# First full version of the embedding lookup, pairwise bilinear interaction and three-layer MLP, as a hand-synchronised five-engine pipeline

A Trainium2 kernel in raw Bass, reviewed for correctness before it was run.

## The reference

~~~python
import numpy as np
import jax
import jax.numpy as jnp
def _softmax(x, axis=-1):
    return jax.nn.softmax(x, axis=axis)
def _gelu(x):
    return jax.nn.gelu(x, approximate=True)
def _silu(x):
    return jax.nn.silu(x)
def _sigmoid(x):
    return jax.nn.sigmoid(x)
def _layernorm(x, axis=-1, eps=1e-05):
    m = jnp.mean(x, axis=axis, keepdims=True)
    v = jnp.var(x, axis=axis, keepdims=True)
    return (x - m) / jnp.sqrt(v + eps)
def _scatter_add(tgt, idx, src, axis=0):
    return tgt.at[idx].add(src)
def _segment_sum(src, seg, n):
    return jax.ops.segment_sum(src, seg, n)
kernel_name = 'mk_dlrm_tower_d1_rec_r8_303dd6'
def setup_inputs(seed: int=0):
    np.random.seed(seed)
    _w = jnp.asarray
    def _rec_inputs():
        import jax
        import jax.numpy as jnp
        _tk = jax.random.key(seed)
        dense_ctx = jax.random.normal(jax.random.fold_in(_tk, 190), (1024, 16), jnp.float32)
        ids = jnp.stack([jax.random.randint(jax.random.fold_in(_tk, 200 + f), (1024,), 0, v, jnp.int32) for f, v in enumerate([12500, 125000, 1000, 12500, 12500, 125000, 12500, 125000, 1000, 1000, 1000, 1000, 1250, 1000, 1250, 12500, 1250, 1000, 12500, 1250, 12500, 12500, 1250, 1000, 1250, 1250, 1000, 1000, 1000, 1000, 1000, 1000])], axis=1)
        tbl_0 = 0.05 * jax.random.normal(jax.random.fold_in(_tk, 500 + 0), (12500, 64), jnp.float32)
        tbl_1 = 0.05 * jax.random.normal(jax.random.fold_in(_tk, 500 + 1), (125000, 64), jnp.float32)
        tbl_2 = 0.05 * jax.random.normal(jax.random.fold_in(_tk, 500 + 2), (1000, 64), jnp.float32)
        tbl_3 = 0.05 * jax.random.normal(jax.random.fold_in(_tk, 500 + 3), (12500, 64), jnp.float32)
        tbl_4 = 0.05 * jax.random.normal(jax.random.fold_in(_tk, 500 + 4), (12500, 64), jnp.float32)
        tbl_5 = 0.05 * jax.random.normal(jax.random.fold_in(_tk, 500 + 5), (125000, 64), jnp.float32)
        tbl_6 = 0.05 * jax.random.normal(jax.random.fold_in(_tk, 500 + 6), (12500, 64), jnp.float32)
        tbl_7 = 0.05 * jax.random.normal(jax.random.fold_in(_tk, 500 + 7), (125000, 64), jnp.float32)
        tbl_8 = 0.05 * jax.random.normal(jax.random.fold_in(_tk, 500 + 8), (1000, 64), jnp.float32)
        tbl_9 = 0.05 * jax.random.normal(jax.random.fold_in(_tk, 500 + 9), (1000, 64), jnp.float32)
        tbl_10 = 0.05 * jax.random.normal(jax.random.fold_in(_tk, 500 + 10), (1000, 64), jnp.float32)
        tbl_11 = 0.05 * jax.random.normal(jax.random.fold_in(_tk, 500 + 11), (1000, 64), jnp.float32)
        tbl_12 = 0.05 * jax.random.normal(jax.random.fold_in(_tk, 500 + 12), (1250, 64), jnp.float32)
        tbl_13 = 0.05 * jax.random.normal(jax.random.fold_in(_tk, 500 + 13), (1000, 64), jnp.float32)
        tbl_14 = 0.05 * jax.random.normal(jax.random.fold_in(_tk, 500 + 14), (1250, 64), jnp.float32)
        tbl_15 = 0.05 * jax.random.normal(jax.random.fold_in(_tk, 500 + 15), (12500, 64), jnp.float32)
        tbl_16 = 0.05 * jax.random.normal(jax.random.fold_in(_tk, 500 + 16), (1250, 64), jnp.float32)
        tbl_17 = 0.05 * jax.random.normal(jax.random.fold_in(_tk, 500 + 17), (1000, 64), jnp.float32)
        tbl_18 = 0.05 * jax.random.normal(jax.random.fold_in(_tk, 500 + 18), (12500, 64), jnp.float32)
        tbl_19 = 0.05 * jax.random.normal(jax.random.fold_in(_tk, 500 + 19), (1250, 64), jnp.float32)
        tbl_20 = 0.05 * jax.random.normal(jax.random.fold_in(_tk, 500 + 20), (12500, 64), jnp.float32)
        tbl_21 = 0.05 * jax.random.normal(jax.random.fold_in(_tk, 500 + 21), (12500, 64), jnp.float32)
        tbl_22 = 0.05 * jax.random.normal(jax.random.fold_in(_tk, 500 + 22), (1250, 64), jnp.float32)
        tbl_23 = 0.05 * jax.random.normal(jax.random.fold_in(_tk, 500 + 23), (1000, 64), jnp.float32)
        tbl_24 = 0.05 * jax.random.normal(jax.random.fold_in(_tk, 500 + 24), (1250, 64), jnp.float32)
        tbl_25 = 0.05 * jax.random.normal(jax.random.fold_in(_tk, 500 + 25), (1250, 64), jnp.float32)
        tbl_26 = 0.05 * jax.random.normal(jax.random.fold_in(_tk, 500 + 26), (1000, 64), jnp.float32)
        tbl_27 = 0.05 * jax.random.normal(jax.random.fold_in(_tk, 500 + 27), (1000, 64), jnp.float32)
        tbl_28 = 0.05 * jax.random.normal(jax.random.fold_in(_tk, 500 + 28), (1000, 64), jnp.float32)
        tbl_29 = 0.05 * jax.random.normal(jax.random.fold_in(_tk, 500 + 29), (1000, 64), jnp.float32)
        tbl_30 = 0.05 * jax.random.normal(jax.random.fold_in(_tk, 500 + 30), (1000, 64), jnp.float32)
        tbl_31 = 0.05 * jax.random.normal(jax.random.fold_in(_tk, 500 + 31), (1000, 64), jnp.float32)
        _rk = jax.random.fold_in(_tk, 7)
        W_top1 = 0.0441942 * jax.random.normal(jax.random.fold_in(_tk, 801), (512, 512), jnp.float32)
        W_top2 = 0.0441942 * jax.random.normal(jax.random.fold_in(_tk, 802), (512, 256), jnp.float32)
        W_top3 = 0.0625 * jax.random.normal(jax.random.fold_in(_tk, 803), (256, 1), jnp.float32)
        b_top1 = jnp.zeros((512,), jnp.float32)
        b_top2 = jnp.zeros((256,), jnp.float32)
        return (dense_ctx, ids, tbl_0, tbl_1, tbl_2, tbl_3, tbl_4, tbl_5, tbl_6, tbl_7, tbl_8, tbl_9, tbl_10, tbl_11, tbl_12, tbl_13, tbl_14, tbl_15, tbl_16, tbl_17, tbl_18, tbl_19, tbl_20, tbl_21, tbl_22, tbl_23, tbl_24, tbl_25, tbl_26, tbl_27, tbl_28, tbl_29, tbl_30, tbl_31, W_top1, b_top1, W_top2, b_top2, W_top3)
    dense_ctx, ids, tbl_0, tbl_1, tbl_2, tbl_3, tbl_4, tbl_5, tbl_6, tbl_7, tbl_8, tbl_9, tbl_10, tbl_11, tbl_12, tbl_13, tbl_14, tbl_15, tbl_16, tbl_17, tbl_18, tbl_19, tbl_20, tbl_21, tbl_22, tbl_23, tbl_24, tbl_25, tbl_26, tbl_27, tbl_28, tbl_29, tbl_30, tbl_31, W_top1, b_top1, W_top2, b_top2, W_top3 = _rec_inputs()
    def _L0_rec_setup():
        import jax, jax.numpy as jnp
        import numpy as np
        B = 256
        NUM_FIELDS = 32
        EMBED = 64
        P = NUM_FIELDS * (NUM_FIELDS - 1) // 2
        _ROW, _COL = np.triu_indices(NUM_FIELDS, k=1)
        ROW_IDX = jnp.asarray(_ROW, dtype=jnp.int32)
        COL_IDX = jnp.asarray(_COL, dtype=jnp.int32)
        key = jax.random.key(seed)
        k1, k2 = jax.random.split(key)
        emb_inputs = jax.random.normal(k1, (B, NUM_FIELDS, EMBED), dtype=jnp.float32)
        fan_in = P * EMBED
        fan_out = EMBED
        std = float(np.sqrt(2.0 / (fan_in + fan_out)))
        kernel = jax.random.normal(k2, (EMBED, P, EMBED), dtype=jnp.float32) * std
        return {'emb_inputs': emb_inputs, 'kernel': kernel}
    _L0_rec_all = _L0_rec_setup()
    _L0_rec_in = {k: v for k, v in _L0_rec_all.items() if k in ('kernel',)}
    del _L0_rec_all
    return {'dense_ctx': dense_ctx, 'ids': ids, 'tbl_0': tbl_0, 'tbl_1': tbl_1, 'tbl_2': tbl_2, 'tbl_3': tbl_3, 'tbl_4': tbl_4, 'tbl_5': tbl_5, 'tbl_6': tbl_6, 'tbl_7': tbl_7, 'tbl_8': tbl_8, 'tbl_9': tbl_9, 'tbl_10': tbl_10, 'tbl_11': tbl_11, 'tbl_12': tbl_12, 'tbl_13': tbl_13, 'tbl_14': tbl_14, 'tbl_15': tbl_15, 'tbl_16': tbl_16, 'tbl_17': tbl_17, 'tbl_18': tbl_18, 'tbl_19': tbl_19, 'tbl_20': tbl_20, 'tbl_21': tbl_21, 'tbl_22': tbl_22, 'tbl_23': tbl_23, 'tbl_24': tbl_24, 'tbl_25': tbl_25, 'tbl_26': tbl_26, 'tbl_27': tbl_27, 'tbl_28': tbl_28, 'tbl_29': tbl_29, 'tbl_30': tbl_30, 'tbl_31': tbl_31, 'W_top1': W_top1, 'b_top1': b_top1, 'W_top2': W_top2, 'b_top2': b_top2, 'W_top3': W_top3, 'L0_rec_kernel': _L0_rec_in['kernel']}
def reference(dense_ctx, ids, tbl_0, tbl_1, tbl_2, tbl_3, tbl_4, tbl_5, tbl_6, tbl_7, tbl_8, tbl_9, tbl_10, tbl_11, tbl_12, tbl_13, tbl_14, tbl_15, tbl_16, tbl_17, tbl_18, tbl_19, tbl_20, tbl_21, tbl_22, tbl_23, tbl_24, tbl_25, tbl_26, tbl_27, tbl_28, tbl_29, tbl_30, tbl_31, W_top1, b_top1, W_top2, b_top2, W_top3, L0_rec_kernel):
    import jax
    import jax.numpy as jnp
    def _L0_rec_ref(emb_inputs, kernel):
        import jax, jax.numpy as jnp
        import numpy as np
        B = 256
        NUM_FIELDS = 32
        EMBED = 64
        P = NUM_FIELDS * (NUM_FIELDS - 1) // 2
        _ROW, _COL = np.triu_indices(NUM_FIELDS, k=1)
        ROW_IDX = jnp.asarray(_ROW, dtype=jnp.int32)
        COL_IDX = jnp.asarray(_COL, dtype=jnp.int32)
        p = emb_inputs[:, ROW_IDX]
        q = emb_inputs[:, COL_IDX]
        return jnp.einsum('bne,hne,bnh->bn', p, kernel, q)
    e = jnp.stack([tbl_0[ids[:, 0]], tbl_1[ids[:, 1]], tbl_2[ids[:, 2]], tbl_3[ids[:, 3]], tbl_4[ids[:, 4]], tbl_5[ids[:, 5]], tbl_6[ids[:, 6]], tbl_7[ids[:, 7]], tbl_8[ids[:, 8]], tbl_9[ids[:, 9]], tbl_10[ids[:, 10]], tbl_11[ids[:, 11]], tbl_12[ids[:, 12]], tbl_13[ids[:, 13]], tbl_14[ids[:, 14]], tbl_15[ids[:, 15]], tbl_16[ids[:, 16]], tbl_17[ids[:, 17]], tbl_18[ids[:, 18]], tbl_19[ids[:, 19]], tbl_20[ids[:, 20]], tbl_21[ids[:, 21]], tbl_22[ids[:, 22]], tbl_23[ids[:, 23]], tbl_24[ids[:, 24]], tbl_25[ids[:, 25]], tbl_26[ids[:, 26]], tbl_27[ids[:, 27]], tbl_28[ids[:, 28]], tbl_29[ids[:, 29]], tbl_30[ids[:, 30]], tbl_31[ids[:, 31]]], axis=1)
    z = _L0_rec_ref(e, L0_rec_kernel)
    z = z.reshape(z.shape[0], -1)
    h = jnp.concatenate([z, dense_ctx], axis=1)
    h = jnp.maximum(h @ W_top1 + b_top1, 0.0)
    h = jnp.maximum(h @ W_top2 + b_top2, 0.0)
    y = h @ W_top3
    return y
_drawn_inputs = setup_inputs
def setup_inputs(seed=0):
    import zlib
    import numpy as np
    out = dict(_drawn_inputs(seed))
    spreads = {'b_top1': (0.0, 0.1), 'b_top2': (0.0, 0.1)}
    factors = {'tbl_0': 8.0,
     'tbl_1': 8.0,
     'tbl_2': 8.0,
     'tbl_3': 8.0,
     'tbl_4': 8.0,
     'tbl_5': 8.0,
     'tbl_6': 8.0,
     'tbl_7': 8.0,
     'tbl_8': 8.0,
     'tbl_9': 8.0,
     'tbl_10': 8.0,
     'tbl_11': 8.0,
     'tbl_12': 8.0,
     'tbl_13': 8.0,
     'tbl_14': 8.0,
     'tbl_15': 8.0,
     'tbl_16': 8.0,
     'tbl_17': 8.0,
     'tbl_18': 8.0,
     'tbl_19': 8.0,
     'tbl_20': 8.0,
     'tbl_21': 8.0,
     'tbl_22': 8.0,
     'tbl_23': 8.0,
     'tbl_24': 8.0,
     'tbl_25': 8.0,
     'tbl_26': 8.0,
     'tbl_27': 8.0,
     'tbl_28': 8.0,
     'tbl_29': 8.0,
     'tbl_30': 8.0,
     'tbl_31': 8.0,
     'L0_rec_kernel': 8.0}
    for name, (base, spread) in spreads.items():
        noise = np.random.default_rng([zlib.crc32(name.encode()), seed]).standard_normal(out[name].shape)
        drawn = base * np.exp(spread * noise) if base else spread * noise
        out[name] = jnp.asarray(drawn.astype(out[name].dtype))
    for name, factor in factors.items():
        out[name] = (out[name] * factor).astype(out[name].dtype)
    return out
~~~

## The kernel

A first version; none has passed the check yet.

The kernel gathers 32 embeddings per row, transposes them on the PE, and splits them and the interaction weights into float32r high and low parts, so that two fast matmuls per piece of a block reach near-fp32 accuracy. VectorE multiplies each U block by the partner embeddings, and VectorE and ScalarE share the row sums. The MLP of the previous batch tile is interleaved into the current one. Counting semaphores, prepared three field groups ahead, keep all five engines busy over eight tiles.

~~~python
from contextlib import ExitStack
import numpy as np
import concourse.bass as bass
from concourse import mybir
F32 = mybir.dt.float32
F32R = mybir.dt.float32r
I32 = mybir.dt.int32
ALU = mybir.AluOpType
ACT = mybir.ActivationFunctionType
AX_X = mybir.AxisListType.X
P = 128
FIELDS = 32
EMBED = 64
BATCH = 1024
DENSE = 16
HID1, HID2 = 512, 256
TILES = BATCH // P
PAIRS = FIELDS * (FIELDS - 1) // 2
BANK = 8
FULL = 2 * BANK
GROUP = 4
GROUPS = FIELDS // GROUP
AHEAD = 3
DSLOTS = AHEAD + 1
CHUNK = BANK
CHUNKS = PAIRS // CHUNK
KSLOTS = 4
USLOTS = 3
K_AHEAD = 3
def pair(j, i):
    return j * (j - 1) // 2 + i
def plan_blocks():
    groups = []
    for g in range(GROUPS):
        blocks = []
        for j in range(GROUP * g, GROUP * g + GROUP):
            if j == 0:
                continue
            if j > FULL:
                blocks += [[(j, 0, FULL)], [(j, FULL, j - FULL)]]
            elif blocks and sum(n for _, _, n in blocks[-1]) + j <= FULL:
                blocks[-1].append((j, 0, j))
            else:
                blocks.append([(j, 0, j)])
        groups.append(blocks)
    return groups
GROUP_BLOCKS = plan_blocks()
BLOCKS = [b for g in GROUP_BLOCKS for b in g]
NB = len(BLOCKS)
FIRST = [sum(len(b) for b in GROUP_BLOCKS[:g]) for g in range(GROUPS + 1)]
WIDTH = [sum(n for _, _, n in b) for b in BLOCKS]
START = [sum(WIDTH[:k]) for k in range(NB + 1)]
FULLS = [k for k in range(NB) if WIDTH[k] == FULL]
ON_ACT = set(FULLS[1:13])
NA = len(ON_ACT)
NV = NB - NA
A_INDEX = {k: n for n, k in enumerate(sorted(ON_ACT))}
V_INDEX = {k: n for n, k in enumerate(k for k in range(NB) if k not in ON_ACT)}
assert NB % USLOTS == 0 and NA % 2 == 0 and NV % 2 == 0
MLP_AT = {3: 0, 4: 1, 5: 2, 6: 3}
def chunks_for(k):
    return -(-START[min(k, NB - 1) + 1] // CHUNK)
def build(nc, ids, tables, k_pairs, dense, w1, b1, w2, b2, w3, ident, out):
    with ExitStack() as ctx:
        def sb(name, shape, dt=F32):
            return ctx.enter_context(nc.sbuf_tensor(name, shape, dt))
        def sem(name):
            return ctx.enter_context(nc.semaphore(name))
        k_split = sb("k_split", [P, PAIRS * EMBED], F32R)
        k_raw = sb("k_raw", [EMBED, KSLOTS, CHUNK * EMBED])
        emb = [sb(f"emb{u}", [P, FIELDS * EMBED]) for u in range(2)]
        split_t = sb("split_t", [P, 2, GROUP // 2, 2, P], F32R)
        twice_t = sb("twice_t", [P, DSLOTS, GROUP // 2, 2, 2, P], F32R)
        prod_v = sb("prod_v", [P, 2, FULL * EMBED])
        prod_a = sb("prod_a", [P, 2, FULL * EMBED])
        h0 = [sb(f"h0_{u}", [P, 512]) for u in range(2)]
        h0_t = sb("h0_t", [P, 4, P])
        h1_t = sb("h1_t", [P, 4, P])
        h2_t = sb("h2_t", [P, 2, P])
        y_row = sb("y_row", [1, P])
        w1_sb = sb("w1_sb", [P, 4, HID1])
        w2_sb = sb("w2_sb", [P, 4, HID2])
        w3_sb = sb("w3_sb", [P, 2])
        b1_sb = sb("b1_sb", [P, 4])
        b2_sb = sb("b2_sb", [P, 2])
        id_sb = sb("id_sb", [P, P])
        ids_all = sb("ids_all", [P, TILES, FIELDS], I32)
        ids_now = [sb(f"ids_now{u}", [P, FIELDS], I32) for u in range(2)]
        u_ps = [ctx.enter_context(nc.psum_tensor(f"u_ps{s}", [P, FULL * EMBED], F32)) for s in range(USLOTS)]
        t_ps = ctx.enter_context(nc.psum_tensor("t_ps", [P, 2, GROUP // 2, P], F32))
        mlp_ps = ctx.enter_context(nc.psum_tensor("mlp_ps", [P, 4, P], F32))
        ids_loaded = sem("ids_loaded")
        ids_copied = sem("ids_copied")
        id_loaded = sem("id_loaded")
        weights_loaded = sem("weights_loaded")
        dense_loaded = [sem(f"dense_loaded{u}") for u in range(2)]
        gathered = [[sem(f"gathered{u}_{g}") for g in range(GROUPS)] for u in range(2)]
        k_loaded = [sem(f"k_loaded{s}") for s in range(KSLOTS)]
        k_hi_done = sem("k_hi_done")
        k_lo_done = sem("k_lo_done")
        transposed = sem("transposed")
        hi_done = sem("hi_done")
        lo_done = sem("lo_done")
        doubled = [sem(f"doubled{s}") for s in range(DSLOTS)]
        u_ready = sem("u_ready")
        multiplied = sem("multiplied")
        summed_v = sem("summed_v")
        summed_a = sem("summed_a")
        mlp_mm = sem("mlp_mm")
        mlp_out = sem("mlp_out")
        stored = sem("stored")
        block = ctx.enter_context(nc.Block())
        @block.gpsimd
        def _(pool):
            pool.wait_ge(ids_loaded, 16)
            def tile(t, u):
                nc.gpsimd.tensor_copy(ids_now[u][:], ids_all[:, t, :]).then_inc(ids_copied, 1)
                pool.wait_ge(ids_copied, t + 1)
                for f in range(FIELDS):
                    nc.gpsimd.indirect_dma_start(
                        emb[u][:, f * EMBED:(f + 1) * EMBED], None, tables[f],
                        bass.IndirectOffsetOnAxis(ap=ids_now[u][:, f:f + 1], axis=0),
                    ).then_inc(gathered[u][f // GROUP], 16)
            tile(0, 0)
            tile(1, 1)
            with pool.Fori(1, TILES // 2) as it:
                for u in range(2):
                    t = 2 * it + u
                    pool.wait_ge(multiplied, (t - 1) * NB)
                    tile(t, u)
        @block.sync
        def _(sp):
            sp.dma_start(ids_all[:], ids.rearrange("(t p) f -> p t f", p=P)).then_inc(ids_loaded, 16)
            sp.dma_start(id_sb[:], ident).then_inc(id_loaded, 16)
            def double(t, g):
                sp.wait_ge(lo_done, t * GROUPS + g + 1)
                for parity in range(2):
                    for half in range(2):
                        sp.dma_start(
                            twice_t[half * EMBED:(half + 1) * EMBED, g % DSLOTS, :, parity].bitcast(F32),
                            split_t[parity * EMBED:(parity + 1) * EMBED, g % 2].bitcast(F32),
                        ).then_inc(doubled[g % DSLOTS], 16)
            def load_dense(t, u):
                sp.dma_start(h0[u][:, PAIRS:], dense[bass.ts(t, P), :]).then_inc(dense_loaded[u], 16)
            def tile(t, u, last=False):
                for g in range(GROUPS):
                    ahead = g + AHEAD
                    if g >= 1:
                        sp.wait_ge(u_ready, t * NB + FIRST[g])
                    if ahead < GROUPS:
                        double(t, ahead)
                    elif not last:
                        double(t + 1, ahead - GROUPS)
                    if g == 0:
                        continue
                    if g == 1:
                        load_dense(t, u)
            for g in range(AHEAD):
                double(0, g)
            sp.dma_start(w1_sb[:], w1.rearrange("(c p) n -> p c n", p=P)).then_inc(weights_loaded, 16)
            sp.dma_start(w2_sb[:], w2.rearrange("(c p) n -> p c n", p=P)).then_inc(weights_loaded, 16)
            sp.dma_start(w3_sb[:], w3).then_inc(weights_loaded, 16)
            sp.dma_start(b1_sb[:], b1).then_inc(weights_loaded, 16)
            sp.dma_start(b2_sb[:], b2).then_inc(weights_loaded, 16)
            tile(0, 0)
            with sp.Fori(1, TILES - 1, 2) as t1:
                for d in range(2):
                    t = t1 + d
                    sp.wait_ge(u_ready, t * NB)
                    tile(t, (1 + d) % 2)
            sp.wait_ge(u_ready, (TILES - 1) * NB)
            tile(TILES - 1, (TILES - 1) % 2, last=True)
            sp.wait_ge(stored, 16 * TILES)
        @block.scalar
        def _(act):
            act.sem_inc(mlp_out, 1)
            def load_k(c):
                act.dma_start(
                    k_raw[:, c % KSLOTS], k_pairs[:, c * CHUNK * EMBED:(c + 1) * CHUNK * EMBED],
                ).then_inc(k_loaded[c % KSLOTS], 16)
            k_next = [0]
            def round_k(upto):
                while k_next[0] < min(upto, CHUNKS):
                    c = k_next[0]
                    act.wait_ge(k_loaded[c % KSLOTS], 16 * (c // KSLOTS + 1))
                    nc.scalar.activation(
                        k_split[0:EMBED, c * CHUNK * EMBED:(c + 1) * CHUNK * EMBED], k_raw[:, c % KSLOTS], ACT.Copy,
                    ).then_inc(k_hi_done, 1)
                    if c >= 1 and c - 1 + KSLOTS < CHUNKS:
                        act.wait_ge(k_lo_done, c)
                        load_k(c - 1 + KSLOTS)
                    k_next[0] += 1
            def round_group(t, g, reused=True):
                act.wait_ge(transposed, t * GROUPS + g + 1)
                if reused:
                    before = g - 2 if g >= 2 else g - 2 + GROUPS
                    turn = (t if g >= 2 else t - 1) * (GROUPS // DSLOTS) + before // DSLOTS
                    act.wait_ge(doubled[before % DSLOTS], 64 * (turn + 1))
                nc.scalar.activation(split_t[:, g % 2, :, 0], t_ps[:, g % 2], ACT.Copy).then_inc(hi_done, 1)
            def sum_block(t, u, k):
                act.wait_ge(multiplied, t * NB + k + 1)
                s = A_INDEX[k] % 2
                for n in range(WIDTH[k]):
                    product = prod_a[:, s, n * EMBED:(n + 1) * EMBED]
                    last = nc.scalar.activation(product, product, ACT.Copy,
                                                accum_out=h0[u][:, START[k] + n:START[k] + n + 1])
                last.then_inc(summed_a, 1)
            def mlp_step(t, step):
                act.wait_ge(mlp_mm, 4 * t + step + 1)
                if step == 0:
                    last = nc.scalar.activation(h0_t[:], mlp_ps[:], ACT.Copy)
                elif step == 1:
                    for m in range(4):
                        last = nc.scalar.activation(h1_t[:, m], mlp_ps[:, m], ACT.Relu, bias=b1_sb[:, m:m + 1])
                elif step == 2:
                    for m in range(2):
                        last = nc.scalar.activation(h2_t[:, m], mlp_ps[:, m], ACT.Relu, bias=b2_sb[:, m:m + 1])
                else:
                    act.wait_ge(stored, 16 * t)
                    last = nc.scalar.activation(y_row[:], mlp_ps[0:1, 0], ACT.Copy)
                last.then_inc(mlp_out, 1)
                if step == 3:
                    act.wait_ge(mlp_out, 4 * t + 5)
                    act.dma_start(out[:, bass.ts(t, P)], y_row[:]).then_inc(stored, 16)
            def tile(t, u, first=False, last=False):
                for g in range(GROUPS):
                    if first:
                        round_k(chunks_for(FIRST[g] + K_AHEAD))
                    if g + AHEAD < GROUPS:
                        round_group(t, g + AHEAD)
                    elif not last:
                        round_group(t + 1, g + AHEAD - GROUPS)
                    if not first and g in MLP_AT:
                        mlp_step(t - 1, MLP_AT[g])
                    for k in range(FIRST[g], FIRST[g + 1]):
                        if first:
                            round_k(chunks_for(k + K_AHEAD + 1))
                        if k in ON_ACT:
                            sum_block(t, u, k)
            for c in range(KSLOTS):
                load_k(c)
            round_k(chunks_for(0))
            for g in range(AHEAD):
                round_group(0, g, reused=g >= 2)
            act.wait_ge(weights_loaded, 80)
            tile(0, 0, first=True)
            with act.Fori(1, TILES - 1, 2) as t1:
                for d in range(2):
                    tile(t1 + d, (1 + d) % 2)
            tile(TILES - 1, (TILES - 1) % 2, last=True)
            for step in range(4):
                mlp_step(TILES - 1, step)
        @block.vector
        def _(dve):
            k_next = [0]
            def split_k(upto):
                while k_next[0] < min(upto, CHUNKS):
                    c = k_next[0]
                    cols = slice(c * CHUNK * EMBED, (c + 1) * CHUNK * EMBED)
                    dve.wait_ge(k_hi_done, c + 1)
                    nc.vector.tensor_tensor(k_split[EMBED:P, cols], k_raw[:, c % KSLOTS],
                                            k_split[0:EMBED, cols].bitcast(F32), ALU.subtract).then_inc(k_lo_done, 1)
                    k_next[0] += 1
            def split_group(t, g):
                dve.wait_ge(hi_done, t * GROUPS + g + 1)
                nc.vector.tensor_tensor(split_t[:, g % 2, :, 1], t_ps[:, g % 2],
                                        split_t[:, g % 2, :, 0].bitcast(F32), ALU.subtract).then_inc(lo_done, 1)
            def multiply(t, u, k):
                dve.wait_ge(u_ready, t * NB + k + 1)
                if k in ON_ACT:
                    a = A_INDEX[k]
                    if a >= 2 or not isinstance(t, int) or t > 0:
                        dve.wait_ge(summed_a, t * NA + a - 1)
                    product = prod_a[:, a % 2]
                else:
                    product = prod_v[:, V_INDEX[k] % 2]
                at = 0
                for j, i, n in BLOCKS[k]:
                    cols = slice(at * EMBED, (at + n) * EMBED)
                    last = nc.vector.tensor_tensor(product[:, cols], u_ps[k % USLOTS][:, cols],
                                                   emb[u][:, i * EMBED:(i + n) * EMBED], ALU.mult)
                    at += n
                last.then_inc(multiplied, 1)
            def sum_block(t, u, k):
                dve.wait_ge(multiplied, t * NB + k + 1)
                product = prod_v[:, V_INDEX[k] % 2, 0:WIDTH[k] * EMBED]
                nc.vector.tensor_reduce(h0[u][:, START[k]:START[k] + WIDTH[k]],
                                        product.rearrange("p (n e) -> p n e", e=EMBED), AX_X, ALU.add,
                                        ).then_inc(summed_v, 1)
            def tile(t, u, first=False, last=False):
                pending = None
                for g in range(GROUPS):
                    for k in range(FIRST[g], FIRST[g + 1]):
                        if first:
                            split_k(chunks_for(k + K_AHEAD))
                        if k == FIRST[g + 1] - 1:
                            if g + AHEAD < GROUPS:
                                split_group(t, g + AHEAD)
                            elif not last:
                                split_group(t + 1, g + AHEAD - GROUPS)
                        multiply(t, u, k)
                        if pending is not None:
                            sum_block(t, u, pending)
                            pending = None
                        if k not in ON_ACT:
                            pending = k
                if pending is not None:
                    sum_block(t, u, pending)
            split_k(chunks_for(0))
            for g in range(AHEAD):
                split_group(0, g)
            tile(0, 0, first=True)
            with dve.Fori(1, TILES - 1, 2) as t1:
                for d in range(2):
                    tile(t1 + d, (1 + d) % 2)
            tile(TILES - 1, (TILES - 1) % 2, last=True)
        @block.tensor
        def _(pe):
            def transpose_group(t, g, u, reused=True):
                turn = (t // 2 if isinstance(t, int) else (t - u) // 2) + 1
                pe.wait_ge(gathered[u][g], 16 * GROUP * turn)
                if reused:
                    pe.wait_ge(lo_done, t * GROUPS + g - 1)
                for m in range(GROUP // 2):
                    f = GROUP * g + 2 * m
                    last = nc.tensor.transpose(t_ps[:, g % 2, m], emb[u][:, f * EMBED:(f + 2) * EMBED], id_sb[:])
                last.then_inc(transposed, 1)
            def block_u(t, k):
                if k >= USLOTS or not isinstance(t, int) or t > 0:
                    pe.wait_ge(multiplied, t * NB + k + 1 - USLOTS)
                at = 0
                for j, i, n in BLOCKS[k]:
                    slot = j // GROUP % DSLOTS
                    done = 0
                    while done < n:
                        m = min(n - done, BANK - (at + done) % BANK)
                        dst = u_ps[k % USLOTS][:, (at + done) * EMBED:(at + done + m) * EMBED]
                        src = k_split[:, (pair(j, i) + done) * EMBED:(pair(j, i) + done + m) * EMBED]
                        for part in range(2):
                            last = nc.tensor.matmul(dst, twice_t[:, slot, j % GROUP // 2, j % 2, part], src,
                                                    start=(part == 0), stop=(part == 1))
                        done += m
                    at += n
                last.then_inc(u_ready, 1)
            def mlp_step(t, u, step):
                pe.wait_ge(mlp_out, 4 * t + step + 1)
                if step == 0:
                    pe.wait_ge(summed_v, (t + 1) * NV)
                    pe.wait_ge(summed_a, (t + 1) * NA)
                    turn = (t // 2 if isinstance(t, int) else (t - u) // 2) + 1
                    pe.wait_ge(dense_loaded[u], 16 * turn)
                    for c in range(4):
                        last = nc.tensor.transpose(mlp_ps[:, c], h0[u][:, c * P:(c + 1) * P], id_sb[:])
                elif step == 1:
                    for m in range(4):
                        for c in range(4):
                            last = nc.tensor.matmul(mlp_ps[:, m], w1_sb[:, c, m * P:(m + 1) * P], h0_t[:, c],
                                                    start=(c == 0), stop=(c == 3))
                elif step == 2:
                    for m in range(2):
                        for c in range(4):
                            last = nc.tensor.matmul(mlp_ps[:, m], w2_sb[:, c, m * P:(m + 1) * P], h1_t[:, c],
                                                    start=(c == 0), stop=(c == 3))
                else:
                    for c in range(2):
                        last = nc.tensor.matmul(mlp_ps[0:1, 0], w3_sb[:, c:c + 1], h2_t[:, c],
                                                start=(c == 0), stop=(c == 1))
                last.then_inc(mlp_mm, 1)
            def tile(t, u, first=False, last=False):
                for g in range(GROUPS):
                    if g + AHEAD < GROUPS:
                        transpose_group(t, g + AHEAD, u)
                    elif not last:
                        transpose_group(t + 1, g + AHEAD - GROUPS, 1 - u)
                    if not first and g in MLP_AT:
                        mlp_step(t - 1, 1 - u, MLP_AT[g])
                    pe.wait_ge(doubled[g % DSLOTS], 64 * (t * (GROUPS // DSLOTS) + g // DSLOTS + 1))
                    for k in range(FIRST[g], FIRST[g + 1]):
                        if first:
                            pe.wait_ge(k_lo_done, chunks_for(k))
                        block_u(t, k)
            pe.wait_ge(id_loaded, 16)
            for g in range(AHEAD):
                transpose_group(0, g, 0, reused=g >= 2)
            pe.wait_ge(weights_loaded, 80)
            tile(0, 0, first=True)
            with pe.Fori(1, TILES - 1, 2) as t1:
                for d in range(2):
                    tile(t1 + d, (1 + d) % 2)
            tile(TILES - 1, (TILES - 1) % 2, last=True)
            for step in range(4):
                mlp_step(TILES - 1, (TILES - 1) % 2, step)
def by_partition(v):
    return np.ascontiguousarray(np.asarray(v).reshape(-1, P).T)
def kernel(**inputs):
    import concourse.bacc as bacc
    from concourse.bass_utils import run_bass_kernel_spmd
    order = [i * (2 * FIELDS - i - 1) // 2 + j - i - 1 for j in range(FIELDS) for i in range(j)]
    w1 = np.asarray(inputs["W_top1"])
    k = np.asarray(inputs["L0_rec_kernel"])
    arrays = {
        "ids": np.asarray(inputs["ids"]),
        "k_pairs": np.ascontiguousarray(k[:, order, :]).reshape(EMBED, PAIRS * EMBED),
        "dense": np.asarray(inputs["dense_ctx"]),
        "w1": np.concatenate([w1[:PAIRS][order], w1[PAIRS:]], axis=0),
        "b1": by_partition(inputs["b_top1"]),
        "w2": np.asarray(inputs["W_top2"]),
        "b2": by_partition(inputs["b_top2"]),
        "w3": by_partition(inputs["W_top3"]),
        "ident": np.eye(P, dtype=np.float32),
    }
    for f in range(FIELDS):
        arrays[f"tbl_{f}"] = np.asarray(inputs[f"tbl_{f}"])
    nc = bacc.Bacc("TRN2", target_bir_lowering=False, num_devices=1)
    ap = {n: nc.dram_tensor(n, a.shape, mybir.dt.from_np(a.dtype), kind="ExternalInput").ap()
          for n, a in arrays.items()}
    out = nc.dram_tensor("out", (1, BATCH), F32, kind="ExternalOutput").ap()
    build(nc, ap["ids"], [ap[f"tbl_{f}"] for f in range(FIELDS)], ap["k_pairs"], ap["dense"],
          ap["w1"], ap["b1"], ap["w2"], ap["b2"], ap["w3"], ap["ident"], out)
    r = run_bass_kernel_spmd(nc, [arrays], core_ids=[0])
    return r.results[0]["out"].reshape(BATCH, 1)
~~~

## The check

The check is the build for the chip, then a run in the instruction-level simulator with its race detector on. The run must end, and the outputs must be finite and agree with the reference within bounds. The ways it can end:

A. it passes
B. a data race: two accesses to the same memory (SBUF, PSUM or DRAM) that nothing orders, a PSUM bank conflict among them
C. a semaphore race: a wait that different increments can meet, or an increment or clear that is not ordered with a wait and can change what the wait sees
D. deadlock or hang: instructions wait on each other for ever, whether the build finds the cycle, the simulator stops, or the run times out
E. NaN or inf turns up in an output or on the way
F. wrong values: finite, but they differ from the reference by more than the check allows
G. a read of memory that was never written or still holds another tile's data, or an access out of bounds
H. the build refuses the kernel: no space, an operand or instruction that the hardware rules do not allow, or a check of the builder such as low-precision accumulation
I. the chip stops the program with an error

## The review, before the run

**Plan numbers.** `plan_blocks` gives 1, 2, 4, 4, 7, 8, 8, 8 blocks per group. So NB = 42, FIRST = 0, 1, 3, 7, 11, 18, 26, 34, 42, NA = 12 and NV = 30. All the asserts hold.

**Space.** SBUF comes to about 212,320 bytes per partition against about 212,992 usable, which is tight but fits. PSUM is three two-bank `u_ps` slots plus one bank each for `t_ps` and `mlp_ps`, exactly eight banks.

**Least trusted: `t_ps`.** The tensor is `[P, 2, GROUP // 2, P]` fp32, which is 512 words or 2 KiB. Both halves of this double buffer therefore lie in one PSUM bank, on all four quadrants.
- PE writes half `g % 2`. ACT reads it in `round_group`, then DVE reads it in `split_group`.
- The only reuse guard is `pe.wait_ge(lo_done, t * GROUPS + g - 1)`, which covers group g-2. Nothing makes the transpose of group g wait for the reads of group g-1.
- In the prologue, groups 0 and 1 are transposed with `reused=False`. PE may write half 1 while ACT copies half 0.
- Later, PE can start group g+4 after `block_u(k_last)`, which needs only block k_last-3 multiplied. DVE runs `split_group(t, g + 3)` just before multiplying k_last, so the two are unordered.
- ACT rounding group g+1 is likewise unordered with DVE splitting group g.
- By bytes these accesses are disjoint, but by bank they are not. The Trainium skill ("PSUM — Partial Sum Buffer") says two engines on one bank and quadrant collide even at disjoint columns, reads against reads included, and asks for guarding by bank. A detector that follows banks must report this.

**Other buffers, checked.**
- `u_ps`: block k waits for `multiplied` through k-3. The slots occupy separate banks, and no matmul crosses a bank.
- `mlp_ps`: PE and ACT alternate strictly. `mlp_out` is 1 plus 4 per tile, and the waits are 4t+step+1.
- `split_t`: ACT waits for the group g-2 copies at `64 * (turn + 1)`, and four DMAs of 16 make 64.
- `twice_t`: `double(t, g+3)` follows `u_ready` through group g-1, the last user of that slot.
- `k_raw`: chunk c+3 loads only after `k_lo_done >= c`.
- `emb` and `ids_now`: Pool waits for `(t - 1) * NB`, so all readers from tile t-2 are done.
- `prod_a`: DVE waits for `t * NA + a - 1`, which is block a-2. NA is even, so slots match across tiles.
- `prod_v`: the reduce waits for its multiply. The later overwrite is a same-engine write after read, in order of issue, with no wait that covers the read.
- `h0`: sums and dense columns fill all 512 columns. Reuse two tiles later follows PE's transpose through `u_ready`.
- `y_row`: guarded by `stored` before the overwrite and by `mlp_out` before the DMA.

**Deadlock.** In tile 0, ACT's `round_k(chunks_for(k + K_AHEAD + 1))` can wait for DVE to reach block k+1. DVE needs from ACT only earlier sums, an earlier `round_group` and chunks already rounded, so it gets there. The `last` conditions agree on all engines. The loop covers tiles 1 to 6, and turn counts give 64, 128 and so on for each `gathered` semaphore.

**Semaphore races.** Shared DMA semaphores are always waited on for the full sum, and the next use is issued after that wait. No wait was found that a wrong increment could satisfy.

**Layout and numerics.** `order` maps (j, i) to the upper-triangle index, and the kernel and W_top1 rows are permuted alike. Contracting [k_hi; k_lo] with e_hi and then e_lo gives all four products. Bias and w3 layouts match the matmuls. No unwritten columns are read.

**Build.** The float32r tile filled by a DMA through `.bitcast(F32)` avoids a cast on the SP queue. Whether the builder wants a rounding producer there is open, as are the register-valued waits.

Chances: A 15%, B 60%, C 4%, D 4%, E 1%, F 3%, G 2%, H 10%, I 1%.

Forecast: B.

## The result

The version failed with a data race.

~~~text
PsumBankConflict: PSUM bank conflict (core 0): PE WRITE(t_ps) and the earlier Activation READ(t_ps) both use PSUM bank 6, partitions 0-31, and nothing orders them: the earlier instruction is Activation instruction #6 and engine PE is only synchronized with Activation instructions through #0. Two engines may not access one 2048-byte PSUM bank within the same 32-partition quadrant at the same time, reads included and whether or not their bytes overlap (here partitions 0-127 on Activation and 0-127 on PE): the bank is one single-ported RAM per partition and the hardware does not arbitrate. On trn2 the NEFF runs to completion and NRT reports TRAINIUM_NC_ERROR_TYPE_PSUM_COLLISION (NRT_EXEC_COMPLETED_WITH_ERR, code 1004), a colliding read can return corrupted data and a colliding Activation or DVE write is mostly dropped; measured for every pairing of a PE write, an Activation read or write and a DVE read or write in one block, clean across quadrants and across banks. Order the two with a semaphore wait, or put them on different banks. (neuron-cc's scheduler fences such pairs, in a pass concourse does not run; Tile serializes the accesses to each PSUM bank.)
Prior Instruction I-786 : ACT Activation wait:S[transposed]>=1 out=[dt.float32r@split_t_set:[[1024, 128], [256, 2], [1, 128]]] in=[dt.float32@t_ps_set:[[512, 128], [1, 256]], 0, 1, 0] func=ActivationFunctionType.Copy  update:S[hi_done]++1
Current Instruction I-3263 :  PE Matmult wait:S[gathered0_1]>=64 out=[dt.float32@t_ps_set+256:[[512, 128], [1, 128]]] in=[dt.float32@id_sb_set:[[128, 128], [1, 128]], dt.float32@emb0_set+256:[[2048, 128], [1, 128]]] start_tensor_calc=True stop_tensor_calc=True is_transpose=True tile_size=(128, 128) tile_position=(0, 0) 
~~~

## The repair

A later version passed the same check. Against the failing version:

~~~diff
--- before.py
+++ after.py
@@ -60,6 +60,8 @@
 MLP_AT = {3: 0, 4: 1, 5: 2, 6: 3}
 def chunks_for(k):
     return -(-START[min(k, NB - 1) + 1] // CHUNK)
+def turn_block(g):
+    return min(FIRST[g] + USLOTS, FIRST[g + 1]) - 1
 def build(nc, ids, tables, k_pairs, dense, w1, b1, w2, b2, w3, ident, out):
     with ExitStack() as ctx:
         def sb(name, shape, dt=F32):
@@ -87,7 +89,8 @@
         ids_all = sb("ids_all", [P, TILES, FIELDS], I32)
         ids_now = [sb(f"ids_now{u}", [P, FIELDS], I32) for u in range(2)]
         u_ps = [ctx.enter_context(nc.psum_tensor(f"u_ps{s}", [P, FULL * EMBED], F32)) for s in range(USLOTS)]
-        t_ps = ctx.enter_context(nc.psum_tensor("t_ps", [P, 2, GROUP // 2, P], F32))
+        t_ps = ctx.enter_context(nc.psum_tensor("t_ps", [P, 512], F32))[:, 0:GROUP // 2 * P].rearrange(
+            "p (m b) -> p m b", b=P)
         mlp_ps = ctx.enter_context(nc.psum_tensor("mlp_ps", [P, 4, P], F32))
         ids_loaded = sem("ids_loaded")
         ids_copied = sem("ids_copied")
@@ -113,9 +116,15 @@
         @block.gpsimd
         def _(pool):
             pool.wait_ge(ids_loaded, 16)
+            copies_register = pool.alloc_register("copies")
             def tile(t, u):
+                copies = t + 1
+                if not isinstance(t, int):
+                    pool.reg_mov(copies_register, t + 1)
+                    copies = pool.snap(copies_register)
                 nc.gpsimd.tensor_copy(ids_now[u][:], ids_all[:, t, :]).then_inc(ids_copied, 1)
-                pool.wait_ge(ids_copied, t + 1)
+                pool.wait_ge(ids_loaded, 16)
+                pool.wait_ge(ids_copied, copies)
                 for f in range(FIELDS):
                     nc.gpsimd.indirect_dma_start(
                         emb[u][:, f * EMBED:(f + 1) * EMBED], None, tables[f],
@@ -144,15 +153,10 @@
                 sp.dma_start(h0[u][:, PAIRS:], dense[bass.ts(t, P), :]).then_inc(dense_loaded[u], 16)
             def tile(t, u, last=False):
                 for g in range(GROUPS):
-                    ahead = g + AHEAD
-                    if g >= 1:
-                        sp.wait_ge(u_ready, t * NB + FIRST[g])
-                    if ahead < GROUPS:
-                        double(t, ahead)
+                    if g + AHEAD < GROUPS:
+                        double(t, g + AHEAD)
                     elif not last:
-                        double(t + 1, ahead - GROUPS)
-                    if g == 0:
-                        continue
+                        double(t + 1, g + AHEAD - GROUPS)
                     if g == 1:
                         load_dense(t, u)
             for g in range(AHEAD):
@@ -165,10 +169,7 @@
             tile(0, 0)
             with sp.Fori(1, TILES - 1, 2) as t1:
                 for d in range(2):
-                    t = t1 + d
-                    sp.wait_ge(u_ready, t * NB)
-                    tile(t, (1 + d) % 2)
-            sp.wait_ge(u_ready, (TILES - 1) * NB)
+                    tile(t1 + d, (1 + d) % 2)
             tile(TILES - 1, (TILES - 1) % 2, last=True)
             sp.wait_ge(stored, 16 * TILES)
         @block.scalar
@@ -186,9 +187,9 @@
                     nc.scalar.activation(
                         k_split[0:EMBED, c * CHUNK * EMBED:(c + 1) * CHUNK * EMBED], k_raw[:, c % KSLOTS], ACT.Copy,
                     ).then_inc(k_hi_done, 1)
-                    if c >= 1 and c - 1 + KSLOTS < CHUNKS:
-                        act.wait_ge(k_lo_done, c)
-                        load_k(c - 1 + KSLOTS)
+                    if c >= 2 and c - 2 + KSLOTS < CHUNKS:
+                        act.wait_ge(k_lo_done, c - 1)
+                        load_k(c - 2 + KSLOTS)
                     k_next[0] += 1
             def round_group(t, g, reused=True):
                 act.wait_ge(transposed, t * GROUPS + g + 1)
@@ -196,7 +197,7 @@
                     before = g - 2 if g >= 2 else g - 2 + GROUPS
                     turn = (t if g >= 2 else t - 1) * (GROUPS // DSLOTS) + before // DSLOTS
                     act.wait_ge(doubled[before % DSLOTS], 64 * (turn + 1))
-                nc.scalar.activation(split_t[:, g % 2, :, 0], t_ps[:, g % 2], ACT.Copy).then_inc(hi_done, 1)
+                nc.scalar.activation(split_t[:, g % 2, :, 0], t_ps, ACT.Copy).then_inc(hi_done, 1)
             def sum_block(t, u, k):
                 act.wait_ge(multiplied, t * NB + k + 1)
                 s = A_INDEX[k] % 2
@@ -226,10 +227,6 @@
                 for g in range(GROUPS):
                     if first:
                         round_k(chunks_for(FIRST[g] + K_AHEAD))
-                    if g + AHEAD < GROUPS:
-                        round_group(t, g + AHEAD)
-                    elif not last:
-                        round_group(t + 1, g + AHEAD - GROUPS)
                     if not first and g in MLP_AT:
                         mlp_step(t - 1, MLP_AT[g])
                     for k in range(FIRST[g], FIRST[g + 1]):
@@ -237,6 +234,11 @@
                             round_k(chunks_for(k + K_AHEAD + 1))
                         if k in ON_ACT:
                             sum_block(t, u, k)
+                        if k == turn_block(g):
+                            if g + AHEAD < GROUPS:
+                                round_group(t, g + AHEAD)
+                            elif not last:
+                                round_group(t + 1, g + AHEAD - GROUPS)
             for c in range(KSLOTS):
                 load_k(c)
             round_k(chunks_for(0))
@@ -263,7 +265,7 @@
                     k_next[0] += 1
             def split_group(t, g):
                 dve.wait_ge(hi_done, t * GROUPS + g + 1)
-                nc.vector.tensor_tensor(split_t[:, g % 2, :, 1], t_ps[:, g % 2],
+                nc.vector.tensor_tensor(split_t[:, g % 2, :, 1], t_ps,
                                         split_t[:, g % 2, :, 0].bitcast(F32), ALU.subtract).then_inc(lo_done, 1)
             def multiply(t, u, k):
                 dve.wait_ge(u_ready, t * NB + k + 1)
@@ -273,7 +275,10 @@
                         dve.wait_ge(summed_a, t * NA + a - 1)
                     product = prod_a[:, a % 2]
                 else:
-                    product = prod_v[:, V_INDEX[k] % 2]
+                    v = V_INDEX[k]
+                    if v >= 2 or not isinstance(t, int) or t > 0:
+                        dve.wait_ge(summed_v, t * NV + v - 1)
+                    product = prod_v[:, v % 2]
                 at = 0
                 for j, i, n in BLOCKS[k]:
                     cols = slice(at * EMBED, (at + n) * EMBED)
@@ -316,14 +321,14 @@
             tile(TILES - 1, (TILES - 1) % 2, last=True)
         @block.tensor
         def _(pe):
-            def transpose_group(t, g, u, reused=True):
+            def transpose_group(t, g, u):
                 turn = (t // 2 if isinstance(t, int) else (t - u) // 2) + 1
                 pe.wait_ge(gathered[u][g], 16 * GROUP * turn)
-                if reused:
-                    pe.wait_ge(lo_done, t * GROUPS + g - 1)
+                if g > 0 or not isinstance(t, int) or t > 0:
+                    pe.wait_ge(lo_done, t * GROUPS + g)
                 for m in range(GROUP // 2):
                     f = GROUP * g + 2 * m
-                    last = nc.tensor.transpose(t_ps[:, g % 2, m], emb[u][:, f * EMBED:(f + 2) * EMBED], id_sb[:])
+                    last = nc.tensor.transpose(t_ps[:, m], emb[u][:, f * EMBED:(f + 2) * EMBED], id_sb[:])
                 last.then_inc(transposed, 1)
             def block_u(t, k):
                 if k >= USLOTS or not isinstance(t, int) or t > 0:
@@ -368,10 +373,6 @@
                 last.then_inc(mlp_mm, 1)
             def tile(t, u, first=False, last=False):
                 for g in range(GROUPS):
-                    if g + AHEAD < GROUPS:
-                        transpose_group(t, g + AHEAD, u)
-                    elif not last:
-                        transpose_group(t + 1, g + AHEAD - GROUPS, 1 - u)
                     if not first and g in MLP_AT:
                         mlp_step(t - 1, 1 - u, MLP_AT[g])
                     pe.wait_ge(doubled[g % DSLOTS], 64 * (t * (GROUPS // DSLOTS) + g // DSLOTS + 1))
@@ -379,9 +380,14 @@
                         if first:
                             pe.wait_ge(k_lo_done, chunks_for(k))
                         block_u(t, k)
+                        if k == turn_block(g):
+                            if g + AHEAD < GROUPS:
+                                transpose_group(t, g + AHEAD, u)
+                            elif not last:
+                                transpose_group(t + 1, g + AHEAD - GROUPS, 1 - u)
             pe.wait_ge(id_loaded, 16)
             for g in range(AHEAD):
-                transpose_group(0, g, 0, reused=g >= 2)
+                transpose_group(0, g, 0)
             pe.wait_ge(weights_loaded, 80)
             tile(0, 0, first=True)
             with pe.Fori(1, TILES - 1, 2) as t1:
~~~

## Which parts matter

Each of these was run through the same check:

- the repair without its part at lines 116 to 155 (from `def tile(t, u):`) of the failing version: passed the check
- the repair without its part at lines 229 to 240 (from `if g + AHEAD < GROUPS:`) of the failing version: passed the check
- only the part of the repair at lines 63 to 90 (from `def build(nc, ids, tables, k_pairs, dense, w1, b1, w2, b2, w3, ident, `) of the failing version: was refused by the build ("AssertionError: activation free size mismatch: AP[0] has 256 elements per partition, AP[1] has 128 elements per partition /   line 421, in kernel: build(nc, ap["ids"], [ap[f"tbl_{f}"] for f in range(FIELDS)], ap["k_pairs"], ap["dense"], /   line 177, in build: @block.scalar")
- the repair without its part at lines 168 to 199 (from `t = t1 + d`) of the failing version: was refused by the build ("AssertionError: activation free size mismatch: AP[0] has 256 elements per partition, AP[1] has 128 elements per partition /   line 427, in kernel: build(nc, ap["ids"], [ap[f"tbl_{f}"] for f in range(FIELDS)], ap["k_pairs"], ap["dense"], /   line 178, in build: @block.scalar")
- the repair without its part at lines 266 to 276 (from `nc.vector.tensor_tensor(split_t[:, g % 2, :, 1], t_ps[:, g % 2],`) of the failing version: was refused by the build ("AssertionError: tensor_tensor free size mismatch: AP[0] has 256 elements per partition, AP[1] has 128 elements per partition /   line 421, in kernel: build(nc, ap["ids"], [ap[f"tbl_{f}"] for f in range(FIELDS)], ap["k_pairs"], ap["dense"], /   line 255, in build: @block.vector")
- the repair without its part at lines 319 to 384 (from `def transpose_group(t, g, u, reused=True):`) of the failing version: was refused by the build ("AssertionError: matmul output free dimension mismatch: expected 128 (rhs free dimension), but got 1 /   line 423, in kernel: build(nc, ap["ids"], [ap[f"tbl_{f}"] for f in range(FIELDS)], ap["k_pairs"], ap["dense"], /   line 322, in build: @block.tensor")

## Why

**The fault.** `t_ps` is allocated as `[P, 2, GROUP // 2, P]` in fp32. That is 2 × 2 × 128 = 512 words, or 2048 bytes per partition. Both halves of this double buffer are therefore the same PSUM bank, on all 128 partitions.

PE writes half `g % 2`. ACT reads it in `round_group`, and DVE reads it in `split_group`. The only guard on PE is `pe.wait_ge(lo_done, t * GROUPS + g - 1)`. It covers group g-2, the last user of the same half, and not group g-1 in the other half. In the prologue `reused=g >= 2` leaves that wait out for groups 0 and 1, where its value, -1 or 0, would have ordered nothing anyway.

**How the message arises.** The prior instruction waits on `transposed` at 1 and reads `t_ps` from offset 0, so it is ACT's `round_group` for group 0. The current one writes `t_ps_set+256` from `emb0_set+256`. With g = 1 and m = 0, f is 4 and 4 × 64 = 256, so it is PE's first transpose of group 1. Its only wait is on `gathered0_1`, which DMAs raise. Nothing PE has waited on follows ACT's read. The bytes are disjoint, but the bank and the quadrants are the same.

By the code, two more pairs are unordered. One is PE's transpose of a later group g+1 against DVE's read of group g and, for some groups, ACT's. The other is ACT rounding group g+1 against DVE splitting group g. The message names neither.

**What removes it.** By the code, the cure is the new wait in `transpose_group`, `pe.wait_ge(lo_done, t * GROUPS + g)`, applied to every group but the very first. `lo_done` rises once per group, so that value means group g-1 has been split. DVE's split itself waits for `hi_done`, which follows ACT's read. PE, ACT, DVE and PE again now form one chain per group, and the ACT against DVE pair is closed too, because ACT waits for `transposed`. This orders the real accesses; it does not hide them from the checker.

With that chain a second half serves no purpose, so the repair keeps 256 words of a full-bank `t_ps` and drops the `g % 2` index. By the code, that shape without the new wait would turn the bank conflict into an overlap of bytes as well (not run).

**What the runs decide.** The repair passed without its part from `def tile(t, u):`, which holds Pool's register and extra wait and the removed `u_ready` waits inside SP's `tile`. It also passed without its part that moves ACT's `round_group` from the start of each group to `turn_block(g)`: the range, lines 229 to 240, takes in both the removed and the added call. Moving it is not the cure.

All the other partial runs were refused because `t_ps` then had one shape where it is declared and another where it is used. They show only that the new shape has to be applied everywhere.

**Not settled.**
- Whether PE's move to `turn_block(g)` is needed. By the code it gives DVE time to finish the previous split before PE waits.
- Whether the new `summed_v` wait on `prod_v`, the later `load_k`, or the removed `u_ready` waits around SP's loop matter to the check.

By the code, the smallest change that orders these accesses keeps both halves and the old placement, and changes only the guard in `transpose_group` to `lo_done` at `t * GROUPS + g`, skipped only for group 0 of tile 0. It was not run, so whether the version would then pass the whole check is not shown. Giving each half its own bank would need another bank, and `u_ps`, `t_ps` and `mlp_ps` already take all eight.

## On a chip

Yes, whenever the accesses overlap in time: the tool message and the Trainium skill's "PSUM — Partial Sum Buffer" page both say that the hardware does not arbitrate, that the run ends with status 1004, and that a colliding read can return wrong data. Here such a read could put wrong values into the embedding parts. How often the two would meet on a chip is not shown.

## The review in hindsight

The review was right, and it named the very pair the tool reported: "PE may write half 1 while ACT copies half 0", in the prologue. It ties this to `reused=False`, but the old guard would have held nothing there: for group 1 of tile 0 it waits for `lo_done` at 0.

The deciding step was to size `t_ps` in bytes. It found "512 words or 2 KiB" and concluded that both halves lie in one bank. It then asked which group the `lo_done` guard really covers and found group g-2.

It also separated byte overlap from bank overlap. Without that, the double buffer looks correct.

One point stays open. The review closed `prod_v` as "a same-engine write after read, in order", while the repair adds a `summed_v` wait there. No run isolates that line, so it is neither confirmed nor refuted.

## What to carry to other kernels

When a PSUM tensor is double-buffered, work out its size per partition: two halves inside one 2048-byte bank share it, and two engines on them in the same 32-partition quadrant at the same time collide even at disjoint columns, reads included. A guard that waits only for the last user of the same half is then too weak. Check that the writer also waits for every reader of the other half, and that readers on two different engines are ordered with each other. Halves in different banks do not collide with each other, but each still needs the wait for its own last user. Check the first trips separately, because a "not reused yet" exemption, or a wait whose value is still zero or less, leaves nothing to order the write with a read of the other half.
